# A change to a kernel

A Trainium2 kernel in raw Bass. Each change is traced through the code before it is run; then its result is given, and at the end why.

## The inputs

From the reference program:

~~~python
kernel_name = 'mk_seq_postln_d1_jaxref_r8_e421c1'
~~~

The reference program's inputs, by name, type and shape:

~~~text
L0_attn_x: float32 [4, 256, 512]
L0_attn_wq: float32 [512, 512]
L0_attn_wk: float32 [512, 512]
L0_attn_wv: float32 [512, 512]
L0_attn_wo: float32 [512, 512]
L0_ffn_w_gate: float32 [1376, 512]
L0_ffn_w_up: float32 [1376, 512]
L0_ffn_w_down: float32 [512, 1376]
~~~

## The kernel

This version passes the check below.

~~~python
import concourse.bass as bass
from concourse import mybir
from contextlib import ExitStack
F32 = mybir.dt.float32
F32R = mybir.dt.float32r
ALU = mybir.AluOpType
ACT = mybir.ActivationFunctionType
P = 128
B, T, C, H, D = 4, 256, 512, 32, 16
INTER = 1376
NI = -(-INTER // P)
NT = T // P
NTT = B * NT
NC = C // P
NBLK = H // 2
NG = H // 4
SLOT = 64
KROWS = 3 * D
SW = 3 * P
BIG = 1.0e30
HUGE = 3.0e38
MAGIC = 1.5 * 2.0 ** 23
EPS = 1e-5
HALF = 512
NHALF = B * T // HALF
K_ID = 0
K_MASK = K_ID + P
K_ROT = K_MASK + 2 * P
K_HALF = K_ROT + 4 * NT
NK = K_HALF + 1
R_S, R_PT, R_QKT, R_SM, R_P, R_PTS, R_RQ = 2, 2, 3, 3, 3, 7, 3
LAG_PT, LAG_AV = 3, 5
STEPS = H + LAG_AV
PREV = [("back", 2, -1, 1, 1, 1), ("back", 3, -1, 0, 2, 1), ("chan", 1, -1, 1, 4, 1),
        ("outp", 0, -1, 0, 6, NC), ("outp", 1, -1, 1, 10, NC)]
OWN = [("back", 0, 0, 0, 22, 1), ("back", 1, 0, 0, 24, 1), ("chan", 0, 0, 0, 26, 1)]
NEXT = [("proj", 0, 1, 0, 14, NC), ("proj", 1, 1, 1, 18, NC), ("proj", 2, 1, 1, 23, NC),
        ("proj", 3, 1, 0, 28, NC), ("proj", 4, 1, 1, 30, NC), ("proj", 5, 1, 0, 33, NC)]
FFN0 = [("yt", 0, 0, 1, 16, 1), ("yt", 1, 0, 0, 18, 1), ("yt", 2, 0, 1, 20, 1), ("yt", 3, 0, 0, 28, 1)]
def by_step(items):
    return sorted(items, key=lambda x: x[4])
SHARED = {
    "before": NEXT,
    "first": by_step(OWN + NEXT),
    "middle": by_step(PREV + OWN + NEXT),
    "last": by_step(PREV + OWN + FFN0),
    "after": PREV,
}
BEFORE = {"first": "before", "middle": "middle", "last": "middle", "after": "last"}
HI_STEP = {28: 0, 29: 1, 30: 2, 33: 3}
def layer(nc, xT, x, wqkvo, wgu, wd, consts, out):
    ctx = ExitStack()
    with ctx:
        def sb(name, shape, dt, where=ctx):
            return where.enter_context(nc.sbuf_tensor(name, shape, dt))
        K = sb("K", [P, NK], F32)
        ident = K[:, K_ID:K_ID + P]
        mask = K[:, K_MASK:K_MASK + 2 * P]
        Y = sb("Y", [P, NTT * C], F32)
        gu_raw = sb("gu_raw", [P, 2, 2 * NC * P], F32)
        wd_raw = sb("wd_raw", [P, 2, C], F32)
        identr = sb("identr", [P, P], F32R)
        ph1 = ctx.enter_context(ExitStack())
        WQH = sb("WQH", [P, 3, NC, C], F32R, ph1)
        WQL = sb("WQL", [P, 3, NC, C], F32R, ph1)
        WOH = sb("WOH", [P, NC, C], F32R, ph1)
        WOL = sb("WOL", [P, NC, C], F32R, ph1)
        with ExitStack() as ph0:
            w_raw = sb("w_raw", [P, 4, NC, C], F32, ph0)
        QS = sb("QS", [P, 2, NT, NBLK * P], F32R, ph1)
        XR = sb("XR", [P, NC, T], F32, ph1)
        XH = sb("XH", [P, NC, T], F32R, ph1)
        XL = sb("XL", [P, NC, T], F32R, ph1)
        RES = sb("RES", [P, NT, C], F32, ph1)
        T1 = sb("T1", [P, 2, C], F32, ph1)
        RQ = sb("RQ", [P, R_RQ, C], F32, ph1)
        V = sb("V", [P, NT, H, 32], F32, ph1)
        QKT = sb("QKT", [P, R_QKT, 2, T], F32R, ph1)
        SM = sb("SM", [P, R_SM, SW], F32, ph1)
        PR = sb("PR", [P, R_P, SW], F32, ph1)
        PTS = sb("PTS", [P, R_PTS, SW], F32, ph1)
        nb = sb("nb", [P, H, NT], F32, ph1)
        OT = sb("OT", [P, NG, T], F32, ph1)
        rden = sb("rden", [P, 4, H // 2], F32, ph1)
        ON = sb("ON", [P, NT, C], F32, ph1)
        OH = sb("OH", [P, NC, T], F32R, ph1)
        OL = sb("OL", [P, NC, T], F32R, ph1)
        mv = sb("mv", [P, NT, 8], F32, ph1)
        st = sb("st", [P, NT, 6], F32, ph1)
        ph1.close()
        GH = sb("GH", [P, 2, 2 * NC * P], F32R)
        GL = sb("GL", [P, 2, 2 * NC * P], F32R)
        YH = [sb("YH0", [P, NC, HALF], F32R)]
        YL = [sb("YL0", [P, NC, HALF], F32R)]
        YH.append(sb("YH1", [P, NC, HALF], F32R))
        YL.append(sb("YL1", [P, NC, HALF], F32R))
        DH = sb("DH", [P, NI, C], F32R)
        DL = sb("DL", [P, NI, C], F32R)
        IQ = sb("IQ", [P, NI * B * T], F32R)
        f_sil = sb("f_sil", [P, 2, HALF], F32)
        f_v = sb("f_v", [P, HALF], F32)
        f_c = sb("f_c", [P, 2, HALF], F32)
        f_r = sb("f_r", [P, 2, HALF], F32)
        f_d = sb("f_d", [P, 2, HALF], F32)
        f_s = sb("f_s", [P, 2, HALF], F32)
        f_e = sb("f_e", [P, 2, HALF], F32)
        z = sb("z", [P, 2, C], F32)
        o = sb("o", [P, 2, C], F32)
        mz = sb("mz", [P, 2, 8], F32)
        sz = sb("sz", [P, 2, 6], F32)
        bank = [ctx.enter_context(nc.psum_tensor(f"bank{i}", [P, 512], F32)) for i in range(8)]
        bJ, bAV, bTR, bS, bPT = bank[0:2], bank[2], bank[3], bank[4:6], bank[6:8]
        bD, bG, bU = bank[2:4], bank[4:6], bank[6:8]
        names = """k_in identr pool_tick dve_tick w_in0 w_in1 w_in2 w_in3 w_hi w_lo v_init pads xt_in xn_in xh xl
                   proj t1 rope hi lo v_sb tr qkt sc sm pr pt pts pv ot ob rd on oT oh ol yp res ln_dve ln_var
                   ln_rstd y_out yt yh yl gu_in0 gu_in1 wd_in0 wd_in1 gu_hi gu_lo wd_hi wd_lo g_mm u_mm sil f_dve
                   f_round f_sgn iq dn d_sb o_clip o_round o_sgn o_pool o_dve z_var z_rstd z_out
                   stored0 stored1""".split()
        S = {n: ctx.enter_context(nc.semaphore("s_" + n)) for n in names}
        block = ctx.enter_context(nc.Block())
        def wait(eng, name, value):
            if not (isinstance(value, int) and value <= 0):
                eng.wait_ge(S[name], value)
        def rounds(eng, run):
            run(-1, "before")
            run(0, "first")
            with eng.Fori(1, B - 1) as b:
                run(b, "middle")
            run(B - 1, "last")
            run(B, "after")
        def steps(kind):
            return range(STEPS) if kind in ("first", "middle", "last") else range(0)
        def finished(kind, s):
            return [i for i in SHARED[kind] if i[4] + i[5] == s]
        @block.sync
        def _(sp):
            def load_xt(b):
                wait(sp, "xl", b)
                sp.dma_start(XR[:, :, :], xT[bass.ds(b, 1)].rearrange("o (c p) t -> p (o c) t", p=P)).then_inc(S["xt_in"], 16)
            def load_xn(b):
                wait(sp, "y_out", b * NT)
                sp.dma_start(RES[:, :, :], x[bass.ds(b, 1)].rearrange("o (t p) c -> p (o t) c", p=P)).then_inc(S["xn_in"], 16)
            load_xt(0)
            for w in range(4):
                sp.dma_start(w_raw[:, w, :, :], wqkvo[w].rearrange("(c p) n -> p c n", p=P)).then_inc(S[f"w_in{w}"], 16)
                if w == 0:
                    sp.dma_start(K[:, :], consts).then_inc(S["k_in"], 16)
            load_xt(1)
            load_xn(0)
            with sp.Fori(2, B) as b:
                load_xt(b)
                load_xn(b - 1)
            load_xn(B - 1)
            def weights(i, slot):
                wait(sp, "gu_lo", i - 1)
                sp.dma_start(gu_raw[:, slot, :], wgu[bass.ds(i, 1)].rearrange("o p n -> p (o n)")).then_inc(S[f"gu_in{slot}"], 16)
                wait(sp, "wd_lo", i - 1)
                sp.dma_start(wd_raw[:, slot, :], wd[bass.ds(i, 1)].rearrange("o p n -> p (o n)")).then_inc(S[f"wd_in{slot}"], 16)
            weights(0, 0)
            weights(1, 1)
            with sp.Fori(2, NI - 1, 2) as i:
                weights(i, 0)
                weights(i + 1, 1)
            weights(NI - 1, 0)
            for t in range(NTT):
                sp.wait_ge(S["z_out"], t + 1)
                sp.dma_start(out[t * P:(t + 1) * P, :], o[:, t % 2, :]).then_inc(S[f"stored{t % 2}"], 16)
            for r in range(2):
                sp.wait_ge(S[f"stored{r}"], 16 * NTT // 2)
        @block.gpsimd
        def _(pool):
            nc.gpsimd.memset(V[:, :, :, :], 0.0).then_inc(S["v_init"], 1)
            pool.wait_ge(S["v_init"], 1)
            nc.gpsimd.memset(V[:, :, :, D:D + 1], 1.0).then_inc(S["v_init"], 1)
            def split_gu(i, slot):
                pool.wait_ge(S["gu_hi"], i + 1)
                nc.gpsimd.tensor_tensor(GL[:, slot, :], gu_raw[:, slot, :], GH[:, slot, :].bitcast(F32), ALU.subtract).then_inc(S["gu_lo"], 1)
            def split_wd(i, slot):
                pool.wait_ge(S["wd_hi"], i + 1)
                at = bass.ds(i, 1)
                nc.gpsimd.tensor_tensor(DL[:, at, :].rearrange("p o n -> p (o n)"), wd_raw[:, slot, :],
                                        DH[:, at, :].rearrange("p o n -> p (o n)").bitcast(F32), ALU.subtract).then_inc(S["wd_lo"], 1)
            def run(b, kind):
                if kind in ("middle", "last", "after"):
                    for t in range(NT):
                        pool.wait_ge(S["ln_var"], (b - 1) * NT + t + 1)
                        nc.gpsimd.tensor_tensor(mv[:, t, 3:4], mv[:, t, 2:3], K[:, K_HALF:K_HALF + 1], ALU.pow).then_inc(S["ln_rstd"], 1)
                if kind in ("before", "first", "middle"):
                    n = b + 1
                    pool.wait_ge(S["xh"], n + 1)
                    nc.gpsimd.tensor_tensor(XL[:, :, :], XR[:, :, :], XH[:, :, :].bitcast(F32), ALU.subtract).then_inc(S["xl"], 1)
                    for m in range(4):
                        a, t = divmod(m, NT)
                        pool.wait_ge(S["hi"], n * 4 + m + 1)
                        q = RQ[:, m % R_RQ, :].rearrange("p (h d) -> p h d", d=D)
                        s = QS[:, a, t, :].rearrange("p (h k d) -> p h k d", k=4, d=D)
                        nc.gpsimd.tensor_tensor(s[:, :, 2 - a, :], q, s[:, :, 0, :].bitcast(F32), ALU.subtract).then_inc(S["lo"], 1)
                if kind == "last":
                    split_gu(0, 0)
                    split_gu(1, 1)
            rounds(pool, run)
            split_wd(0, 0)
            split_wd(1, 1)
            with pool.Fori(2, NI - 1, 2) as i:
                for u in range(2):
                    split_gu(i + u, u)
                    split_wd(i + u, u)
            split_gu(NI - 1, 0)
            split_wd(NI - 1, 0)
            def rest(t):
                r = t % 2
                pool.wait_ge(S["o_round"], t + 1)
                nc.gpsimd.tensor_tensor(f_d[:, r, :], f_r[:, r, :], f_c[:, r, :], ALU.subtract).then_inc(S["o_pool"], 1)
                pool.wait_ge(S["o_pool"], 2 * t + 1)
                nc.gpsimd.tensor_tensor(f_e[:, r, :], f_d[:, r, :], f_r[:, r, :], ALU.mult).then_inc(S["o_pool"], 1)
            rest(0)
            for t in range(NTT):
                if t + 1 < NTT:
                    rest(t + 1)
                pool.wait_ge(S["z_var"], t + 1)
                nc.gpsimd.tensor_tensor(mz[:, t % 2, 3:4], mz[:, t % 2, 2:3], K[:, K_HALF:K_HALF + 1], ALU.pow).then_inc(S["z_rstd"], 1)
        @block.scalar
        def _(act):
            def w_hi(w):
                act.wait_ge(S[f"w_in{w}"], 16)
                nc.scalar.activation(WQH[:, w, :, :] if w < 3 else WOH[:, :, :], w_raw[:, w, :, :], ACT.Copy).then_inc(S["w_hi"], 1)
            def x_hi(n):
                act.wait_ge(S["xt_in"], n * 16 + 16)
                wait(act, "proj", n * 6)
                nc.scalar.activation(XH[:, :, :], XR[:, :, :], ACT.Copy).then_inc(S["xh"], 1)
            def sine(n, m, bank):
                a, t = divmod(m, NT)
                act.wait_ge(S["proj"], n * 6 + m + 1)
                wait(act, "rope", n * 4 + m - 1)
                sin = K[:, K_ROT + 4 * t + 2 * a + 1:K_ROT + 4 * t + 2 * a + 2]
                nc.scalar.activation(T1[:, m % 2, :], bJ[bank][:, :], ACT.Copy, scale=sin).then_inc(S["t1"], 1)
            def values(n, t, bank):
                act.wait_ge(S["proj"], n * 6 + 4 + t + 1)
                wait(act, "pv", n * NG)
                act.wait_ge(S["v_init"], 2)
                nc.scalar.activation(V[:, t, :, 0:D], bJ[bank][:, :].rearrange("p (h d) -> p h d", d=D), ACT.Copy).then_inc(S["v_sb"], 1)
            def high(n, m):
                a, t = divmod(m, NT)
                act.wait_ge(S["rope"], n * 4 + m + 1)
                wait(act, "tr", n * NBLK)
                act.wait_ge(S["w_lo"], 4)
                q = RQ[:, m % R_RQ, :].rearrange("p (h o d) -> p h o d", o=1, d=D).broadcast_to((P, H, 2, D))
                s = QS[:, a, t, :].rearrange("p (h k d) -> p h k d", k=4, d=D)
                s = s[:, :, 0:2, :] if a == 0 else s[:, :, 0:3:2, :]
                nc.scalar.activation(s, q, ACT.Copy).then_inc(S["hi"], 1)
            def qkt(b, j):
                act.wait_ge(S["tr"], b * NBLK + j + 1)
                wait(act, "sc", b * H + max(2 * (j - R_QKT + 1), 0))
                nc.scalar.activation(QKT[:, j % R_QKT, :, :], bTR[:, :].rearrange("p (a t) -> p a t", a=2), ACT.Copy).then_inc(S["qkt"], 1)
            def exps(b, h):
                act.wait_ge(S["sm"], b * H + h + 1)
                wait(act, "pt", b * H + max(h - R_P + 1, 0))
                for t in range(NT):
                    cols = slice(0, P) if t == 0 else slice(P, SW)
                    last = nc.scalar.activation(PR[:, h % R_P, cols], SM[:, h % R_SM, cols], ACT.Exp, bias=nb[:, h, t:t + 1], scale=-1.0)
                last.then_inc(S["pr"], 1)
            def pv_out(b, g):
                act.wait_ge(S["pv"], b * NG + g + 1)
                wait(act, "ob", b * 4)
                nc.scalar.activation(OT[:, g, :], bAV[:, 0:T], ACT.Copy).then_inc(S["ot"], 1)
            def chan_hi(n, k, bank):
                act.wait_ge(S["oT"], n * 2 + k + 1)
                wait(act, "yp", n * NT)
                nc.scalar.activation(OH[:, 2 * k:2 * k + 2, :], bJ[bank][:, :].rearrange("p (c t) -> p c t", c=2), ACT.Copy).then_inc(S["oh"], 1)
            def y_hi(t, bank):
                half, r = divmod(t, NTT // NHALF)
                act.wait_ge(S["yt"], t + 1)
                nc.scalar.activation(YH[half][:, :, r * P:(r + 1) * P], bJ[bank][:, :].rearrange("p (c t) -> p c t", c=NC), ACT.Copy).then_inc(S["yh"], 1)
            def shared(b, item):
                kind, n, rel, bank, _, _ = item
                if kind == "proj" and n < 4:
                    sine(b + rel, n, bank)
                elif kind == "proj":
                    values(b + rel, n - 4, bank)
                elif kind == "chan":
                    chan_hi(b + rel, n, bank)
                elif kind == "yt":
                    y_hi(n, bank)
            def split_gu(i, slot, used):
                act.wait_ge(S[f"gu_in{slot}"], (i - slot) * 8 + 16)
                wait(act, "u_mm", used)
                nc.scalar.activation(GH[:, slot, :], gu_raw[:, slot, :], ACT.Copy).then_inc(S["gu_hi"], 1)
            def split_wd(i, slot):
                act.wait_ge(S[f"wd_in{slot}"], (i - slot) * 8 + 16)
                nc.scalar.activation(DH[:, bass.ds(i, 1), :].rearrange("p o n -> p (o n)"), wd_raw[:, slot, :], ACT.Copy).then_inc(S["wd_hi"], 1)
            def run(b, kind):
                if kind == "before":
                    x_hi(0)
                    w_hi(0)
                    act.wait_ge(S["k_in"], 16)
                    nc.scalar.activation(identr[:, :], ident, ACT.Copy).then_inc(S["identr"], 1)
                    w_hi(1)
                    sine(0, 0, 0)
                    sine(0, 1, 1)
                    w_hi(2)
                    sine(0, 2, 1)
                    w_hi(3)
                    high(0, 0)
                    sine(0, 3, 0)
                    for m in range(1, 4):
                        high(0, m)
                    values(0, 0, 1)
                    values(0, 1, 0)
                    return
                if kind == "after":
                    return
                qkt(b, 0)
                qkt(b, 1)
                for s in steps(kind):
                    if s % 2 == 0 and s // 2 + 2 < NBLK:
                        qkt(b, s // 2 + 2)
                    if s < H:
                        exps(b, s)
                    if s >= LAG_AV + 3 and (s - LAG_AV) % 4 == 3:
                        pv_out(b, (s - LAG_AV) // 4)
                    for item in finished(kind, s):
                        shared(b, item)
                    if kind != "last":
                        if s == 3:
                            x_hi(b + 1)
                        if s in HI_STEP:
                            high(b + 1, HI_STEP[s])
                    elif s in (24, 30):
                        split_gu(int(s == 30), int(s == 30), 0)
                for item in finished(kind, STEPS):
                    shared(b, item)
            rounds(act, run)
            def silu(n, slot):
                act.wait_ge(S["g_mm"], n + 1)
                nc.scalar.activation(f_sil[:, slot, :], bG[slot][:, :], ACT.Silu, scale=1.0 / 128).then_inc(S["sil"], 1)
            def sign(n):
                act.wait_ge(S["f_round"], n + 1)
                nc.scalar.activation(f_s[:, 0, :], f_r[:, 0, :], ACT.Sign).then_inc(S["f_sgn"], 1)
            silu(0, 0)
            chan_hi(B - 1, 1, 1)
            silu(1, 1)
            act.wait_ge(S["y_out"], NTT)
            split_wd(0, 0)
            split_wd(1, 1)
            for t in range(NTT // 2, NTT):
                y_hi(t, t % 2)
            sign(0)
            sign(1)
            for n in (2, 3):
                silu(n, n % 2)
                sign(n)
                split_gu(n, n % 2, n + 1)
                split_wd(n, n % 2)
            with act.Fori(4, NI - 1, 2) as i:
                for u in range(2):
                    for half in range(NHALF):
                        silu(NHALF * (i + u - 2) + half, half)
                        sign(NHALF * (i + u - 2) + half)
                    split_gu(i + u, u, NHALF * (i + u - 1))
                    split_wd(i + u, u)
            for i in (NI - 3, NI - 2, NI - 1):
                for half in range(NHALF):
                    silu(NHALF * i + half, half)
                    sign(NHALF * i + half)
                if i == NI - 3:
                    split_gu(NI - 1, 0, NHALF * (NI - 2))
                    split_wd(NI - 1, 0)
            for t in range(NTT):
                r = t % 2
                act.wait_ge(S["dn"], t + 1)
                if t >= 2:
                    act.wait_ge(S["o_clip"], t - 1)
                nc.scalar.activation(f_sil[:, r, :], bD[r][:, :], ACT.Copy, scale=128.0).then_inc(S["d_sb"], 1)
                act.wait_ge(S["o_round"], t + 1)
                if t >= 2:
                    act.wait_ge(S["z_var"], t - 1)
                nc.scalar.activation(f_s[:, r, :], f_r[:, r, :], ACT.Sign).then_inc(S["o_sgn"], 1)
        @block.vector
        def _(dve):
            def w_lo(w):
                dve.wait_ge(S["w_hi"], w + 1)
                hi, lo = (WQH[:, w, :, :], WQL[:, w, :, :]) if w < 3 else (WOH[:, :, :], WOL[:, :, :])
                nc.vector.tensor_tensor(lo, w_raw[:, w, :, :], hi.bitcast(F32), ALU.subtract).then_inc(S["w_lo"], 1)
            def rotate(n, m, bank):
                a, t = divmod(m, NT)
                dve.wait_ge(S["t1"], n * 4 + m + 1)
                wait(dve, "lo", n * 4 + max(m - R_RQ + 1, 0))
                cos = K[:, K_ROT + 4 * t + 2 * a:K_ROT + 4 * t + 2 * a + 1]
                src = bJ[bank][:, :].rearrange("p (h e d) -> p h e d", e=2, d=D // 2)
                sn = T1[:, m % 2, :].rearrange("p (h e d) -> p h e d", e=2, d=D // 2)
                dst = RQ[:, m % R_RQ, :].rearrange("p (h e d) -> p h e d", e=2, d=D // 2)
                nc.vector.scalar_tensor_tensor(out=dst[:, :, 0, :], in0=src[:, :, 0, :], scalar=cos, in1=sn[:, :, 1, :],
                                               op0=ALU.mult, op1=ALU.subtract)
                nc.vector.scalar_tensor_tensor(out=dst[:, :, 1, :], in0=src[:, :, 1, :], scalar=cos, in1=sn[:, :, 0, :],
                                               op0=ALU.mult, op1=ALU.add).then_inc(S["rope"], 1)
            def scores(b, h):
                dve.wait_ge(S["sc"], b * H + h + 1)
                wait(dve, "pr", b * H + max(h - R_SM + 1, 0))
                if not isinstance(b, int):
                    dve.sem_inc(S["dve_tick"], 1)
                for t in range(NT):
                    cols = slice(0, P) if t == 0 else slice(P, SW)
                    m = mask[:, P:2 * P] if t == 0 else mask
                    last = nc.vector.tensor_tensor_reduce(out=SM[:, h % R_SM, cols], in0=bS[h % R_S][:, cols], in1=m, scale=1.0,
                                                          scalar=HUGE, op0=ALU.add, op1=ALU.min, accum_out=nb[:, h, t:t + 1])
                last.then_inc(S["sm"], 1)
            def probs(b, h):
                dve.wait_ge(S["pt"], b * H + h + 1)
                wait(dve, "pv", b * NG + max((h - R_PTS) // 4 + 1, 0))
                nc.vector.tensor_copy(PTS[:, h % R_PTS, :], bPT[h % R_PT][:, 0:SW]).then_inc(S["pts"], 1)
            def normalise(n, u, bank):
                half, t = divmod(u, NT)
                dve.wait_ge(S["ob"], n * 4 + u + 1)
                src = bJ[bank][:, :].rearrange("p (h d) -> p h d", d=32)
                r = rden[:, u, :].rearrange("p (h o) -> p h o", o=1)
                nc.vector.reciprocal(r, src[:, :, D:D + 1]).then_inc(S["rd"], 1)
                wait(dve, "oT", n * 2)
                dve.wait_ge(S["rd"], n * 4 + u + 1)
                nc.vector.tensor_tensor(ON[:, t, half * (C // 2):(half + 1) * (C // 2)].rearrange("p (h d) -> p h d", d=D),
                                        src[:, :, 0:D], r.broadcast_to((P, H // 2, D)), ALU.mult).then_inc(S["on"], 1)
            def chan_lo(n, k, bank):
                dve.wait_ge(S["oh"], n * 2 + k + 1)
                nc.vector.tensor_tensor(OL[:, 2 * k:2 * k + 2, :], bJ[bank][:, :].rearrange("p (c t) -> p c t", c=2),
                                        OH[:, 2 * k:2 * k + 2, :].bitcast(F32), ALU.subtract).then_inc(S["ol"], 1)
            def residual(n, t, bank):
                dve.wait_ge(S["xn_in"], n * 16 + 16)
                dve.wait_ge(S["yp"], n * NT + t + 1)
                nc.vector.tensor_tensor(RES[:, t, :], bJ[bank][:, :], RES[:, t, :], ALU.add).then_inc(S["res"], 1)
                dve.wait_ge(S["res"], n * NT + t + 1)
                nc.vector.bn_stats(st[:, t, :], RES[:, t, :]).then_inc(S["ln_dve"], 1)
                dve.wait_ge(S["ln_dve"], n * 2 * NT + 2 * t + 1)
                if not isinstance(n, int):
                    dve.sem_inc(S["dve_tick"], 1)
                nc.vector.bn_aggr(mv[:, t, 0:2], st[:, t, :]).then_inc(S["ln_dve"], 1)
                dve.wait_ge(S["ln_dve"], n * 2 * NT + 2 * t + 2)
                nc.vector.tensor_scalar(mv[:, t, 2:3], mv[:, t, 1:2], EPS, None, ALU.add).then_inc(S["ln_var"], 1)
            def layernorm(n, t):
                dve.wait_ge(S["ln_rstd"], n * NT + t + 1)
                nc.vector.tensor_scalar(Y[:, bass.ds(n * (NT * C) + t * C, C)], RES[:, t, :], mv[:, t, 0:1], mv[:, t, 3:4],
                                        ALU.subtract, ALU.mult).then_inc(S["y_out"], 1)
            def y_lo(t, bank):
                half, r = divmod(t, NTT // NHALF)
                dve.wait_ge(S["yh"], t + 1)
                nc.vector.tensor_tensor(YL[half][:, :, r * P:(r + 1) * P], bJ[bank][:, :].rearrange("p (c t) -> p c t", c=NC),
                                        YH[half][:, :, r * P:(r + 1) * P].bitcast(F32), ALU.subtract).then_inc(S["yl"], 1)
            def shared(b, item):
                kind, n, rel, bank, _, _ = item
                if kind == "proj" and n < 4:
                    rotate(b + rel, n, bank)
                elif kind == "back":
                    normalise(b + rel, n, bank)
                elif kind == "chan":
                    chan_lo(b + rel, n, bank)
                elif kind == "outp":
                    residual(b + rel, n, bank)
                elif kind == "yt":
                    y_lo(n, bank)
            def run(b, kind):
                if kind == "before":
                    dve.wait_ge(S["k_in"], 16)
                    w_lo(0)
                    w_lo(1)
                    rotate(0, 0, 0)
                    rotate(0, 1, 1)
                    w_lo(2)
                    rotate(0, 2, 1)
                    w_lo(3)
                    rotate(0, 3, 0)
                    dve.wait_ge(S["w_lo"], 4)
                    nc.vector.memset(QS[:, :, :, :].rearrange("p a t (h k) -> p (a t h) k", k=SLOT)[:, :, KROWS:SLOT].bitcast(F32), 0.0).then_inc(S["pads"], 1)
                    return
                if kind == "after":
                    for item in PREV:
                        shared(b, item)
                    for t in range(NT):
                        layernorm(b - 1, t)
                    return
                for s in steps(kind):
                    if s < H:
                        scores(b, s)
                    if LAG_PT <= s < H + LAG_PT:
                        probs(b, s - LAG_PT)
                    for item in finished(kind, s):
                        shared(b, item)
                    if kind != "first":
                        for item in finished(kind, s - 2):
                            if item[0] == "outp":
                                layernorm(b - 1, item[1])
                for item in finished(kind, STEPS):
                    shared(b, item)
            rounds(dve, run)
            def inner(n, at, slot):
                k = [n * 5]
                def link(ins):
                    ins.then_inc(S["f_dve"], 1)
                    k[0] = k[0] + 1
                    dve.wait_ge(S["f_dve"], k[0])
                dve.wait_ge(S["sil"], n + 1)
                dve.wait_ge(S["u_mm"], n + 1)
                link(nc.vector.tensor_tensor(f_v[:, :], f_sil[:, slot, :], bU[slot][:, :], ALU.mult))
                link(nc.vector.tensor_scalar(f_c[:, 0, :], f_v[:, :], -128.0, 127.0, ALU.max, ALU.min))
                nc.vector.tensor_scalar(f_r[:, 0, :], f_c[:, 0, :], MAGIC, -MAGIC, ALU.add, ALU.add).then_inc(S["f_round"], 1)
                dve.wait_ge(S["f_round"], n + 1)
                link(nc.vector.tensor_tensor(f_d[:, 0, :], f_r[:, 0, :], f_c[:, 0, :], ALU.subtract))
                link(nc.vector.tensor_tensor(f_e[:, 0, :], f_d[:, 0, :], f_r[:, 0, :], ALU.mult))
                dve.wait_ge(S["f_sgn"], n + 1)
                link(nc.vector.scalar_tensor_tensor(out=f_d[:, 1, :], in0=f_e[:, 0, :], scalar=0.0, in1=f_s[:, 0, :], op0=ALU.is_gt, op1=ALU.mult))
                nc.vector.tensor_tensor(IQ[:, bass.ds(at, HALF)], f_r[:, 0, :], f_d[:, 1, :], ALU.subtract).then_inc(S["iq"], 1)
            for t in range(NTT // 2, NTT):
                y_lo(t, t % 2)
            inner(0, 0, 0)
            inner(1, B * T, 1)
            inner(2, HALF, 0)
            inner(3, B * T + HALF, 1)
            with dve.Fori(2, NI - 1, 2) as i:
                for u in range(2):
                    for half in range(NHALF):
                        inner(NHALF * (i + u) + half, (i + u) * (B * T) + half * HALF, half)
            for half in range(NHALF):
                inner(NHALF * (NI - 1) + half, (NI - 1) * (B * T) + half * HALF, half)
            def clip(t):
                r = t % 2
                dve.wait_ge(S["d_sb"], t + 1)
                nc.vector.tensor_scalar(f_c[:, r, :], f_sil[:, r, :], -128.0, 127.0, ALU.max, ALU.min).then_inc(S["o_clip"], 1)
                dve.wait_ge(S["o_clip"], t + 1)
                nc.vector.tensor_scalar(f_r[:, r, :], f_c[:, r, :], MAGIC, -MAGIC, ALU.add, ALU.add).then_inc(S["o_round"], 1)
            def second_residual(t):
                r = t % 2
                k = [t * 5]
                def link(ins):
                    ins.then_inc(S["o_dve"], 1)
                    k[0] += 1
                    dve.wait_ge(S["o_dve"], k[0])
                dve.wait_ge(S["o_sgn"], t + 1)
                dve.wait_ge(S["o_pool"], 2 * t + 2)
                link(nc.vector.scalar_tensor_tensor(out=f_v[:, :], in0=f_e[:, r, :], scalar=0.0, in1=f_s[:, r, :], op0=ALU.is_gt, op1=ALU.mult))
                link(nc.vector.tensor_tensor(z[:, r, :], f_r[:, r, :], f_v[:, :], ALU.subtract))
                link(nc.vector.tensor_tensor(z[:, r, :], z[:, r, :], Y[:, t * C:(t + 1) * C], ALU.add))
                link(nc.vector.bn_stats(sz[:, r, :], z[:, r, :]))
                link(nc.vector.bn_aggr(mz[:, r, 0:2], sz[:, r, :]))
                nc.vector.tensor_scalar(mz[:, r, 2:3], mz[:, r, 1:2], EPS, None, ALU.add).then_inc(S["z_var"], 1)
            def second_layernorm(t):
                r = t % 2
                dve.wait_ge(S["z_rstd"], t + 1)
                if t >= 2:
                    dve.wait_ge(S[f"stored{r}"], 16 * (t // 2))
                nc.vector.tensor_scalar(o[:, r, :], z[:, r, :], mz[:, r, 0:1], mz[:, r, 3:4], ALU.subtract, ALU.mult).then_inc(S["z_out"], 1)
            for t in range(NTT + 1):
                if t < NTT:
                    clip(t)
                if t >= 1:
                    second_residual(t - 1)
                    if t < NTT:
                        second_layernorm(t - 1)
            second_layernorm(NTT - 1)
        @block.tensor
        def _(pe):
            def product(dst, c, ah, al, bh, bl):
                nc.tensor.matmul(dst, ah, bh, start=(c == 0), stop=False)
                nc.tensor.matmul(dst, ah, bl, start=False, stop=False)
                return nc.tensor.matmul(dst, al, bh, start=False, stop=(c == NC - 1))
            def wait_read(b, kind, item):
                mine = [i for i in SHARED[kind] if i[3] == item[3]]
                at = mine.index(item)
                if at:
                    name, n, rel = mine[at - 1][:3]
                elif kind == "before":
                    return
                else:
                    name, n, rel = [i for i in SHARED[BEFORE[kind]] if i[3] == item[3]][-1][:3]
                    rel -= 1
                sem, per, count = {"back": ("on", 4, n + 1), "chan": ("ol", 2, n + 1), "outp": ("res", NT, n + 1), "yt": ("yl", 0, n + 1),
                                   "proj": ("rope", 4, n + 1) if n < 4 else ("v_sb", 2, n - 3)}[name]
                wait(pe, sem, (b + rel) * per + count)
            def shared(b, kind, item, c):
                what, n, rel, bank, _, _ = item
                m = b + rel
                dst = bJ[bank]
                if c == 0:
                    wait_read(b, kind, item)
                if what == "proj":
                    w, t = divmod(n, NT)
                    if c == 0:
                        pe.wait_ge(S["xh"], m + 1)
                        pe.wait_ge(S["xl"], m + 1)
                        pe.wait_ge(S["w_lo"], w + 1)
                    tok = slice(t * P, (t + 1) * P)
                    last = product(dst[:, :], c, XH[:, c, tok], XL[:, c, tok], WQH[:, w, c, :], WQL[:, w, c, :])
                    done = "proj"
                elif what == "back":
                    half, t = divmod(n, NT)
                    pe.wait_ge(S["ot"], m * NG + (half + 1) * (NG // 2))
                    for g in range(NG // 2):
                        last = nc.tensor.transpose(dst[:, g * P:(g + 1) * P], OT[:, half * (NG // 2) + g, t * P:(t + 1) * P], ident)
                    done = "ob"
                elif what == "chan":
                    pe.wait_ge(S["on"], m * 4 + 2 * (n + 1))
                    for i in range(2):
                        for t in range(NT):
                            last = nc.tensor.transpose(dst[:, i * T + t * P:i * T + (t + 1) * P],
                                                       ON[:, t, (2 * n + i) * P:(2 * n + i + 1) * P], ident)
                    done = "oT"
                elif what == "outp":
                    if c == 0:
                        pe.wait_ge(S["ol"], m * 2 + 2)
                    tok = slice(n * P, (n + 1) * P)
                    last = product(dst[:, :], c, OH[:, c, tok], OL[:, c, tok], WOH[:, c, :], WOL[:, c, :])
                    done = "yp"
                else:
                    pe.wait_ge(S["y_out"], n + 1)
                    for i in range(NC):
                        last = nc.tensor.transpose(dst[:, i * P:(i + 1) * P], Y[:, n * C + i * P:n * C + (i + 1) * P], ident)
                    done = "yt"
                if c == item[5] - 1:
                    last.then_inc(S[done], 1)
            def stack_t(b, j):
                if j == 0:
                    pe.wait_ge(S["lo"], b * 4 + 4)
                wait(pe, "qkt", b * NBLK + j)
                for a in range(2):
                    for t in range(NT):
                        last = nc.tensor.transpose(bTR[:, a * T + t * P:a * T + (t + 1) * P].bitcast(F32R),
                                                   QS[:, a, t, j * P:(j + 1) * P], identr[:, :])
                last.then_inc(S["tr"], 1)
            def scores(b, h):
                j, half = divmod(h, 2)
                rows = slice(half * SLOT, half * SLOT + KROWS)
                pe.wait_ge(S["qkt"], b * NBLK + j + 1)
                wait(pe, "sm", b * H + max(h - R_S + 1, 0))
                q = QKT[rows, j % R_QKT, 0, :]
                k = QKT[rows, j % R_QKT, 1, :]
                nc.tensor.matmul(bS[h % R_S][:, 0:P], q[:, 0:P], k[:, 0:P], start=True, stop=True)
                nc.tensor.matmul(bS[h % R_S][:, P:SW], q[:, P:T], k[:, 0:T], start=True, stop=True).then_inc(S["sc"], 1)
            def probs_t(b, h):
                pe.wait_ge(S["pr"], b * H + h + 1)
                wait(pe, "pts", b * H + max(h - R_PT + 1, 0))
                for i in range(3):
                    last = nc.tensor.transpose(bPT[h % R_PT][:, i * P:(i + 1) * P], PR[:, h % R_P, i * P:(i + 1) * P], ident)
                last.then_inc(S["pt"], 1)
            def pv(b, g):
                wait(pe, "ot", b * NG + g)
                pe.wait_ge(S["pts"], b * H + 4 * (g + 1))
                if g == 0:
                    pe.wait_ge(S["v_sb"], b * 2 + 2)
                for key, to, cols in ((0, slice(0, T), slice(0, T)), (1, slice(P, T), slice(T, SW))):
                    for r in range(4):
                        h = 4 * g + r
                        last = nc.tensor.matmul(bAV[32 * r:32 * r + 32, to], V[:, key, h, :], PTS[:, h % R_PTS, cols],
                                                start=(key == 0), stop=(key == 1))
                last.then_inc(S["pv"], 1)
            def up(n, i, slot, half, bank):
                pe.wait_ge(S["gu_lo"], i + 1)
                for k, (dst, done, read) in enumerate(((bG, "g_mm", "sil"), (bU, "u_mm", "f_round"))):
                    wait(pe, read, n - 1)
                    wh, wl = (m[:, slot, :].rearrange("p (k c n) -> p k c n", k=2, c=NC) for m in (GH, GL))
                    for c in range(NC):
                        last = product(dst[bank][:, :], c, wh[:, k, c, :], wl[:, k, c, :], YH[half][:, c, :], YL[half][:, c, :])
                    last.then_inc(S[done], 1)
            def run(b, kind):
                if kind == "before":
                    for item in NEXT:
                        for c in range(NC):
                            shared(b, kind, item, c)
                    return
                if kind == "after":
                    for item in PREV:
                        for c in range(item[5]):
                            shared(b, kind, item, c)
                        if item[0:2] == ("back", 3):
                            pe.wait_ge(S["pts"], B * H)
                            pe.wait_ge(S["yl"], NTT // 2)
                            up(0, 0, 0, 0, 0)
                    up(1, 1, 1, 0, 1)
                    return
                if kind == "first":
                    pe.wait_ge(S["pads"], 1)
                    pe.wait_ge(S["identr"], 1)
                stack_t(b, 0)
                stack_t(b, 1)
                for s in steps(kind):
                    if s % 2 == 0 and s // 2 + 2 < NBLK:
                        stack_t(b, s // 2 + 2)
                    if s < H:
                        scores(b, s)
                    if LAG_PT <= s < H + LAG_PT:
                        probs_t(b, s - LAG_PT)
                    if s >= LAG_AV and (s - LAG_AV) % 4 == 3:
                        pv(b, (s - LAG_AV) // 4)
                    for item in SHARED[kind]:
                        if item[4] <= s < item[4] + item[5]:
                            shared(b, kind, item, s - item[4])
            pe.wait_ge(S["k_in"], 16)
            rounds(pe, run)
            pe.wait_ge(S["res"], NTT)
            for t in range(NTT // 2, NTT):
                pe.wait_ge(S["y_out"], t + 1)
                wait(pe, "yl", t - 1)
                for c in range(NC):
                    last = nc.tensor.transpose(bJ[t % 2][:, c * P:(c + 1) * P], Y[:, t * C + c * P:t * C + (c + 1) * P], ident)
                last.then_inc(S["yt"], 1)
            pe.wait_ge(S["yl"], NTT)
            up(2, 0, 0, 1, 0)
            up(3, 1, 1, 1, 1)
            with pe.Fori(2, NI - 1, 2) as i:
                for u in range(2):
                    for half in range(NHALF):
                        up(NHALF * (i + u) + half, i + u, u, half, half)
            for half in range(NHALF):
                up(NHALF * (NI - 1) + half, NI - 1, 0, half, half)
            pe.wait_ge(S["wd_lo"], NI)
            for t in range(NTT):
                wait(pe, "d_sb", t - 1)
                for i in range(NI):
                    if t == 0 and i == NI - 1:
                        pe.wait_ge(S["iq"], NHALF * NI)
                    elif t == 0 and i == 0:
                        pe.wait_ge(S["iq"], NHALF * (NI - 1))
                    a = IQ[:, i * B * T + t * P:i * B * T + (t + 1) * P]
                    nc.tensor.matmul(bD[t % 2][:, :], a, DH[:, i, :], start=(i == 0), stop=False)
                    last = nc.tensor.matmul(bD[t % 2][:, :], a, DL[:, i, :], start=False, stop=(i == NI - 1))
                last.then_inc(S["dn"], 1)
def kernel(**inputs):
    import numpy as np
    import concourse.bacc as bacc
    from concourse.bass_utils import run_bass_kernel_spmd
    def pairs_apart(w):
        return w.reshape(H, D // 2, 2, C).transpose(0, 2, 1, 3).reshape(C, C)
    def padded(w):
        return np.concatenate([w, np.zeros((NI * P - INTER, C), w.dtype)])
    a = {k: np.asarray(v) for k, v in inputs.items()}
    xs = a["L0_attn_x"]
    wqkvo = np.stack([pairs_apart(a["L0_attn_wq"]).T, pairs_apart(a["L0_attn_wk"]).T, a["L0_attn_wv"].T, a["L0_attn_wo"].T])
    gu = np.stack([padded(a["L0_ffn_w_gate"]), padded(a["L0_ffn_w_up"])])
    gu = gu.reshape(2, NI, P, NC, P).transpose(1, 4, 0, 3, 2).reshape(NI, P, 2 * NC * P)
    wd = padded(a["L0_ffn_w_down"].T).reshape(NI, P, C)
    k = np.zeros((P, NK), np.float32)
    k[:, K_ID:K_ID + P] = np.eye(P)
    k[:, K_MASK + P:K_MASK + 2 * P] = np.triu(np.full((P, P), BIG), 1)
    theta = np.arange(T, dtype=np.float32).reshape(NT, P)
    for t in range(NT):
        for j, v in enumerate((-D ** -0.5 * np.cos(theta[t]), -D ** -0.5 * np.sin(theta[t]), np.cos(theta[t]), np.sin(theta[t]))):
            k[:, K_ROT + 4 * t + j] = v
    k[:, K_HALF] = -0.5
    nc = bacc.Bacc("TRN2", target_bir_lowering=False, num_devices=1)
    arrays, args = {}, []
    for name, v in (("xT", xs.transpose(0, 2, 1)), ("x", xs), ("wqkvo", wqkvo), ("wgu", gu), ("wd", wd), ("consts", k)):
        v = np.ascontiguousarray(v)
        arrays[name] = v
        args.append(nc.dram_tensor(name, v.shape, mybir.dt.from_np(v.dtype), kind="ExternalInput").ap())
    args.append(nc.dram_tensor("out", (B * T, C), F32, kind="ExternalOutput").ap())
    layer(nc, *args)
    r = run_bass_kernel_spmd(nc, [arrays], core_ids=[0])
    return r.results[0]["out"].reshape(B, T, C)
~~~

## The check

Each version is built for the chip and then run in the instruction-level simulator with its race detector on. The run must end, and the outputs must be finite and agree with the reference within bounds. A version can fail by a data race, a semaphore race, a deadlock, NaN or inf, wrong values, a read of memory that it has not written, or a refusal by the build. The simulator fills memory that was never written with NaN and refuses most reads of bytes that still belong to an earlier tile.

## Change 1, to the kernel above

~~~diff
--- before.py
+++ after.py
@@ -31,23 +31,24 @@
 R_S, R_PT, R_QKT, R_SM, R_P, R_PTS, R_RQ = 2, 2, 3, 3, 3, 7, 3
 LAG_PT, LAG_AV = 3, 5
 STEPS = H + LAG_AV
-PREV = [("back", 2, -1, 1, 1, 1), ("back", 3, -1, 0, 2, 1), ("chan", 1, -1, 1, 4, 1),
-        ("outp", 0, -1, 0, 6, NC), ("outp", 1, -1, 1, 10, NC)]
-OWN = [("back", 0, 0, 0, 22, 1), ("back", 1, 0, 0, 24, 1), ("chan", 0, 0, 0, 26, 1)]
-NEXT = [("proj", 0, 1, 0, 14, NC), ("proj", 1, 1, 1, 18, NC), ("proj", 2, 1, 1, 23, NC),
-        ("proj", 3, 1, 0, 28, NC), ("proj", 4, 1, 1, 30, NC), ("proj", 5, 1, 0, 33, NC)]
-FFN0 = [("yt", 0, 0, 1, 16, 1), ("yt", 1, 0, 0, 18, 1), ("yt", 2, 0, 1, 20, 1), ("yt", 3, 0, 0, 28, 1)]
+VALUES = [("proj", 4, 0, 0, 0, 1), ("proj", 5, 0, 1, 1, 1)]
+PREV = [("back", 0, -1, 0, 2, 1), ("back", 1, -1, 1, 3, 1), ("back", 2, -1, 0, 4, 1), ("back", 3, -1, 1, 5, 1),
+        ("chan", 0, -1, 0, 6, 1), ("chan", 1, -1, 1, 7, 1), ("outp", 0, -1, 1, 21, NC), ("outp", 1, -1, 1, 29, NC)]
+NEXT = [("proj", 0, 1, 0, 9, NC), ("proj", 1, 1, 1, 13, NC), ("proj", 2, 1, 0, 17, NC), ("proj", 3, 1, 0, 25, NC)]
+FFN0 = [("yt", 0, 0, 0, 10, 1), ("yt", 1, 0, 1, 12, 1), ("yt", 2, 0, 0, 14, 1), ("yt", 3, 0, 1, 16, 1)]
+def chunks(item):
+    return NC if item[0] in ("proj", "outp") else 1
 def by_step(items):
     return sorted(items, key=lambda x: x[4])
 SHARED = {
     "before": NEXT,
-    "first": by_step(OWN + NEXT),
-    "middle": by_step(PREV + OWN + NEXT),
-    "last": by_step(PREV + OWN + FFN0),
+    "first": by_step(VALUES + NEXT),
+    "middle": by_step(VALUES + PREV + NEXT),
+    "last": by_step(VALUES + PREV + FFN0),
     "after": PREV,
 }
 BEFORE = {"first": "before", "middle": "middle", "last": "middle", "after": "last"}
-HI_STEP = {28: 0, 29: 1, 30: 2, 33: 3}
+HI_STEP = {27: 0, 28: 1, 29: 2, 30: 3}
 def layer(nc, xT, x, wqkvo, wgu, wd, consts, out):
     ctx = ExitStack()
     with ctx:
@@ -298,14 +299,12 @@
                     sine(0, 0, 0)
                     sine(0, 1, 1)
                     w_hi(2)
-                    sine(0, 2, 1)
+                    sine(0, 2, 0)
                     w_hi(3)
                     high(0, 0)
                     sine(0, 3, 0)
                     for m in range(1, 4):
                         high(0, m)
-                    values(0, 0, 1)
-                    values(0, 1, 0)
                     return
                 if kind == "after":
                     return
@@ -321,7 +320,7 @@
                     for item in finished(kind, s):
                         shared(b, item)
                     if kind != "last":
-                        if s == 3:
+                        if s == 2:
                             x_hi(b + 1)
                         if s in HI_STEP:
                             high(b + 1, HI_STEP[s])
@@ -336,6 +335,7 @@
             def sign(n):
                 act.wait_ge(S["f_round"], n + 1)
                 nc.scalar.activation(f_s[:, 0, :], f_r[:, 0, :], ACT.Sign).then_inc(S["f_sgn"], 1)
+            chan_hi(B - 1, 0, 0)
             silu(0, 0)
             chan_hi(B - 1, 1, 1)
             silu(1, 1)
@@ -463,7 +463,7 @@
                     rotate(0, 0, 0)
                     rotate(0, 1, 1)
                     w_lo(2)
-                    rotate(0, 2, 1)
+                    rotate(0, 2, 0)
                     w_lo(3)
                     rotate(0, 3, 0)
                     dve.wait_ge(S["w_lo"], 4)
@@ -611,7 +611,7 @@
                     for i in range(NC):
                         last = nc.tensor.transpose(dst[:, i * P:(i + 1) * P], Y[:, n * C + i * P:n * C + (i + 1) * P], ident)
                     done = "yt"
-                if c == item[5] - 1:
+                if c == chunks(item) - 1:
                     last.then_inc(S[done], 1)
             def stack_t(b, j):
                 if j == 0:
@@ -664,7 +664,7 @@
                     return
                 if kind == "after":
                     for item in PREV:
-                        for c in range(item[5]):
+                        for c in range(chunks(item)):
                             shared(b, kind, item, c)
                         if item[0:2] == ("back", 3):
                             pe.wait_ge(S["pts"], B * H)
@@ -688,7 +688,9 @@
                         pv(b, (s - LAG_AV) // 4)
                     for item in SHARED[kind]:
                         if item[4] <= s < item[4] + item[5]:
-                            shared(b, kind, item, s - item[4])
+                            per_step = chunks(item) // item[5]
+                            for c in range(per_step * (s - item[4]), per_step * (s - item[4] + 1)):
+                                shared(b, kind, item, c)
             pe.wait_ge(S["k_in"], 16)
             rounds(pe, run)
             pe.wait_ge(S["res"], NTT)
~~~

### Trace

1. Hunks, in order.
   - Tables: V projections (`proj` 4, 5) move from NEXT to VALUES, rel 0, one step each. `back` 0 and 1 and `chan` 0 move to PREV. `outp` 0 and 1 move to steps 21 and 29 on bank 1. `proj` 0..3 move to steps 9, 13, 17, 25. FFN0 gets new steps and banks. `chunks` is new. HI_STEP becomes 27..30.
   - ACT "before": `sine(0, 2, 0)`, and `values` is dropped. `x_hi(b + 1)` moves to s == 2. `chan_hi(B - 1, 0, 0)` is added after the rounds.
   - DVE "before": `rotate(0, 2, 0)`.
   - PE: the final-chunk test uses `chunks(item)`, and so does the "after" loop. The step loop issues `chunks // item[5]` chunks per step.
   - No hunk touches `block.gpsimd` or `block.sync`.

2. "before", b = -1. PE runs proj 0 (bank 0), 1 (bank 1), 2 (bank 0), 3 (bank 0). For proj 2, `wait_read` finds proj 0 and waits rope >= 1. For proj 3 it finds proj 2, rope >= 3. ACT and DVE use banks 0, 1, 0, 0 as well. `rotate(0, 3, 0)` waits lo >= 1. That needs hi 1, from `high(0, 0)`, which ACT issues ahead of `sine(0, 3, 0)` and which needs w_lo 4. DVE issues `w_lo(3)` ahead of rotate 3. The chain closes, and proj ends at 4.

3. "first", b = 0. At step 0 proj 4 runs four chunks: 4 // 1 = 4, c = 0..3, with the increment at c == 3. Bank 0's earlier item is proj 3 of "before", so it waits rope 4. At step 1 proj 5 makes proj = 6. ACT `values(0, 0, 0)` is at s = 1 and `values(0, 1, 1)` at s = 2. Then `x_hi(1)` waits proj >= 6. Is XH overwritten before the V products read it? That wait closes it. V is ready for `pv(0, 0)` at s = 8 through v_sb >= 2.

4. "first", NEXT for batch 1. proj 0 at s = 9 waits xh >= 2, xl >= 2 and v_sb >= 1. On Pool, kind "first" skips the `ln_var` branch and goes directly to `pool.wait_ge(S["xh"], n + 1)` with n = 1, then increments xl to 2. The wait is met. `high(1, 0)` at s = 27 needs tr >= 16, and `stack_t(0, 15)` is at s = 26. `rotate(1, 3)` at s = 29 needs lo 5, from hi 5 at ACT s = 27. The first round finishes.

5. "middle", b = 1, bank guards. proj 5 on bank 1 looks up the last bank 1 item of "middle", outp 1 with rel -2, so it waits res >= (1-2)*2+2 = 0. That does not cover proj 1, which is what "first" really left in bank 1. Can the matmul overtake `rotate(1, 1)`? PE issued proj 4 one step earlier, behind rope >= 1*4+4 = 8, and rotate 1 is rope 6. The rope wait covers it. At b = 2 the value is 2 and at b = 3 it is 4, matching outp 1 of batches 0 and 1. The register value b - 2 is -1 for one intermediate at b = 1, and the sum is 0; how the expression is lowered is not shown.

6. b = 1, PREV for batch 0. back 0..3 at s = 2..5 wait ot >= 4, 4, 8, 8, all produced by ACT in round 0. Bank 0 holds proj 4, back 0, back 2, chan 0, the last three each behind v_sb or on. chan 0 needs on >= 2 and chan 1 needs on >= 4; normalise runs at DVE s = 3..6. `chan_hi` and `chan_lo` give ol 1 and 2. `pv_out(1, 0)` at s = 8 waits ob >= 4, which is met after back 3. This part closes.

7. b = 1, proj 0 of batch 2 at PE s = 9. With c == 0 it executes `pe.wait_ge(S["xl"], m + 1)`, m = 2, so xl >= 3. Who raises xl to 3? Pool, in its own run(1, "middle"). The code there is in this order: first `for t in range(NT): pool.wait_ge(S["ln_var"], (b - 1) * NT + t + 1)`, that is ln_var >= 1 and then >= 2; only afterwards `pool.wait_ge(S["xh"], n + 1)` and the XL subtraction with `.then_inc(S["xl"], 1)`. Earlier xl increments are n = 0 and n = 1, so the value stands at 2.

8. Who raises ln_var to 1? DVE `residual(0, 0, 1)`, placed by `finished(kind, 25)`, and it first waits `S["yp"]` >= 1. yp is incremented by PE after outp 0's last chunk, at s = 24. ln_var 2 needs outp 1, whose last chunk is at s = 32. PE's stream is in order and is held at s = 9. So PE waits for Pool's xl, Pool waits for DVE's ln_var, and DVE waits for PE's yp, which sits behind the stalled instruction.

9. Does another path break the cycle? `ln_var` is incremented only in `residual`, and `xl` only in that Pool subtraction. Pool performs its instructions in stream order and the wait blocks the stream. In the old tables outp 0 and 1 ended at step 13 and proj 0 began at 14, so yp reached 2 ahead of the xl wait. The new tables reverse that order and Pool's order is untouched.

10. Remaining places. "last", b = 3: yt 0..3 need y_out >= 1..4 and layernorm of batch 1 is at DVE s = 27 and 35 of round 2, so it would be ready. The added `chan_hi(B - 1, 0, 0)` precedes `silu(0, 0)`; PE issues up(0) and then chan 0, neither blocked by the silu. YH0 lies over WQH's third matrix (bytes 16 to 24 KiB of that region), last read by proj 5 at s = 1 of "last" and written after yt 0 at s = 10. No fault there, and this code is not reached.

11. Weighing. The cycle of steps 7 and 8 does not depend on timing; it is met in the first trip of the middle loop. Everything earlier appears ordered and the new access forms are legal. The negative intermediate in step 5 is a small uncertainty. The forecast is a hang at proj 0 of batch 2, with PE, Pool and DVE waiting on each other.

Verdict before the run: it deadlocks (chance of passing: 3 in 100).

### Result

The version deadlocked.

~~~text
DeadlockException: Deadlock detected!
simulate(): machine quiescent with 6 timeline(s) still parked — deadlock:
  Core 0: PE waits for PL, PL waits for DVE, DVE waits for PE.
  The program has branches, so an instruction said to be still to come may never run.
  Core 0: PE is stuck at I-3749 (EventSemaphore, just before kernel.py:559): s_xl (Sem115) is 2 and must be >= 3. PL I-192 (TensorTensor, kernel.py:192) would add 1, but comes 4 instructions after I-184, where PL is stuck.
  Core 0: PL is stuck at I-184 (TensorTensor, kernel.py:188): s_ln_var (Sem140) is 0 and must be >= 1. DVE I-2011 (TensorScalarPtr, kernel.py:436) would add 1, but comes 147 instructions after I-1806, where DVE is stuck; 5 more instructions would add to it.
  Core 0: DVE is stuck at I-1806 (EventSemaphore, just before kernel.py:404): s_sc (Sem124) is 42 and must be >= 43. PE I-3511 (Matmult, kernel.py:633) adds 1 on each pass of its loop, and PE is stuck in that loop at I-3749; 63 more instructions would add to it.
  Core 0: ACT is stuck at I-732 (EventSemaphore, just before kernel.py:255): s_tr (Sem122) is 23 and must be >= 24. PE I-3491 (Matmult, kernel.py:622) adds 1 on each pass of its loop, and PE is stuck in that loop at I-3749; 31 more instructions would add to it.
  Core 0: SP is stuck at I-5410 (FusedRegOps, just before kernel.py:143): s_y_out (Sem142) is 0 and must be >= 2. DVE I-2041 (TensorScalarPtr, kernel.py:439) would add 1, but comes 165 instructions after I-1806, where DVE is stuck; 5 more instructions would add to it.
~~~

## Trying a fix

Steps 7 and 8 found it: PE's `s_xl` 2 of 3, Pool's `s_ln_var` 0 of 1, DVE's `s_sc` 42 of 43. Pool needs XL, first rstd, lows, second rstd. The same late `outp` makes `load_xn(B - 1)` hold back `weights(0, 0)`, which ACT needs at step 24.

~~~diff
--- before.py
+++ after.py
@@ -152,5 +152,4 @@
                 load_xt(b)
                 load_xn(b - 1)
-            load_xn(B - 1)
             def weights(i, slot):
                 wait(sp, "gu_lo", i - 1)
@@ -160,4 +159,5 @@
             weights(0, 0)
             weights(1, 1)
+            load_xn(B - 1)
             with sp.Fori(2, NI - 1, 2) as i:
                 weights(i, 0)
@@ -183,6 +183,6 @@
                                         DH[:, at, :].rearrange("p o n -> p (o n)").bitcast(F32), ALU.subtract).then_inc(S["wd_lo"], 1)
             def run(b, kind):
-                if kind in ("middle", "last", "after"):
-                    for t in range(NT):
+                def rstd(t):
+                    if kind in ("middle", "last", "after"):
                         pool.wait_ge(S["ln_var"], (b - 1) * NT + t + 1)
                         nc.gpsimd.tensor_tensor(mv[:, t, 3:4], mv[:, t, 2:3], K[:, K_HALF:K_HALF + 1], ALU.pow).then_inc(S["ln_rstd"], 1)
@@ -191,4 +191,6 @@
                     pool.wait_ge(S["xh"], n + 1)
                     nc.gpsimd.tensor_tensor(XL[:, :, :], XR[:, :, :], XH[:, :, :].bitcast(F32), ALU.subtract).then_inc(S["xl"], 1)
+                rstd(0)
+                if kind in ("before", "first", "middle"):
                     for m in range(4):
                         a, t = divmod(m, NT)
@@ -197,4 +199,5 @@
                         s = QS[:, a, t, :].rearrange("p (h k d) -> p h k d", k=4, d=D)
                         nc.gpsimd.tensor_tensor(s[:, :, 2 - a, :], q, s[:, :, 0, :].bitcast(F32), ALU.subtract).then_inc(S["lo"], 1)
+                rstd(1)
                 if kind == "last":
                     split_gu(0, 0)
~~~

XL now needs only xh. The first rstd follows DVE step 25 and serves layernorm at 27; the lows follow hi at ACT 27 to 30, and the second rstd serves DVE 35. Putting both rstd after the lows would deadlock, since the fourth hi needs rotate at DVE 29. In "last", weights wait only for y_out 4 through `load_xn(2)`, and their raw buffers lie outside the reused regions. A hidden race over overlaid memory remains the main risk. Chance of passing: 86 in 100.

The patched version passed the check.

The pass confirms the new orders on Pool and SP together; neither was run alone, and the patched version was not run on a chip. The patch cures the fault and keeps the new tables. It gives up issuing the last RES load ahead of the first weights. In the forecast, "wait only for y_out 4" is false: `load_xt(3)` ahead waits `xl` 3 too. "Pool needs" is too strict: by the code, the order given is one that works, and the first low could also come ahead of the first rstd, since its hi at ACT 27 waits for nothing after DVE's layernorm at 27. That other order was not run.

## Why change 1 failed

The deciding rule comes from code and message: a wait holds every later instruction of its stream. Before the change the same Pool order was safe, because `outp` 1 ended at step 13 and `proj` 0 began at 14. SP's order is a second case of the rule, not run alone. A chip would hang too; the Trainium skill's "Debugging Trainium Hangs" lists unsatisfiable semaphore waits as a cause.

The trace in hindsight. The forecast of a hang was right, by the real cause, which steps 7 and 8 follow.

Step 10 is false in "No fault there". It checked `yt` against batch 1's layernorms but not SP: `load_xn(3)` needs `y_out` 6, from batch 2's second layernorm at step 35 of "last", whereas ACT's `split_gu` at step 24 needs the weights that SP issues afterwards. The patched version puts `weights(0, 0)` and `weights(1, 1)` first.

Step 5's doubt about the intermediate -1 is not settled separately, though PE got past that guard to step 9 of the first middle trip, and the patched version passed with the guard unchanged.

To carry over. When a schedule table moves producers past consumers, retrace every engine's in-order stream, including Pool and the SP loads that the diff leaves untouched, for a wait on the moved item placed ahead of an increment now needed earlier.
